# A change to a kernel

A Trainium2 kernel in raw Bass. Each change is traced through the code before it is run; then its result is given, and at the end why.

## The inputs

From the reference program:

~~~python
kernel_name = 'mk_adj_preln_d2_adj_r2_84d26c'
_drawn_inputs = setup_inputs
def setup_inputs(seed: int=0):
    np.random.seed(seed)
    _w = jnp.asarray
    def _rec_inputs():
        import jax
        import jax.numpy as jnp
        _gk = jax.random.key(seed)
        x = -0.0005207 + 1.001 * jax.random.normal(jax.random.fold_in(_gk, 1), (4096, 128), jnp.float32)
        _a = jax.random.bernoulli(jax.random.fold_in(_gk, 2), 0.00195312, (4096, 4096))
        _a = jnp.logical_or(_a, jnp.swapaxes(_a, -1, -2))
        _a = jnp.logical_or(_a, jnp.eye(4096, dtype=bool))
        adj = _a.astype(jnp.int32)
        return (x, adj)
    x, adj = _rec_inputs()
    def _L0_gnn_setup():
        import math
        import jax, jax.numpy as jnp
        import numpy as np
        N = 4096
        F_IN = 128
        F_OUT = 128
        key = jax.random.key(seed)
        ks = jax.random.split(key, 9)
        s = 1.0 / math.sqrt(F_IN)
        return {'x': jax.random.normal(ks[0], (N, F_IN), dtype=jnp.float32), 'adj': jax.random.randint(ks[1], (N, N), 0, 2, dtype=jnp.int32), 'Wq': jax.random.uniform(ks[2], (F_OUT, F_IN), jnp.float32, -s, s), 'bq': jax.random.uniform(ks[3], (F_OUT,), jnp.float32, -s, s), 'Wk': jax.random.uniform(ks[4], (F_OUT, F_IN), jnp.float32, -s, s), 'bk': jax.random.uniform(ks[5], (F_OUT,), jnp.float32, -s, s), 'Wv': jax.random.uniform(ks[6], (F_OUT, F_IN), jnp.float32, -s, s), 'bv': jax.random.uniform(ks[7], (F_OUT,), jnp.float32, -s, s)}
    _L0_gnn_all = _L0_gnn_setup()
    _L0_gnn_in = {k: v for k, v in _L0_gnn_all.items() if k in ('Wq', 'bq', 'Wk', 'bk', 'Wv', 'bv')}
    del _L0_gnn_all
    def _L1_gnn_setup():
        import jax, jax.numpy as jnp
        import numpy as np
        NEG_INF = -9000000000000000.0
        key = jax.random.key(seed)
        k1, k2, k3, k4 = jax.random.split(key, 4)
        N, F = (4096, 128)
        node = jax.random.normal(k1, (N, F), dtype=jnp.float32)
        adj = jax.random.randint(k2, (N, N), 0, 2, dtype=jnp.int32)
        W = jax.random.normal(k3, (F, F), dtype=jnp.float32) * (1.0 / np.sqrt(F))
        a = jax.random.normal(k4, (2 * F, 1), dtype=jnp.float32) * (1.0 / np.sqrt(F))
        return {'node': node, 'adj': adj, 'W': W, 'a': a}
    _L1_gnn_all = _L1_gnn_setup()
    _L1_gnn_in = {k: v for k, v in _L1_gnn_all.items() if k in ('W', 'a')}
    del _L1_gnn_all
    return {'x': x, 'adj': adj, 'L0_gnn_Wq': _L0_gnn_in['Wq'], 'L0_gnn_bq': _L0_gnn_in['bq'], 'L0_gnn_Wk': _L0_gnn_in['Wk'], 'L0_gnn_bk': _L0_gnn_in['bk'], 'L0_gnn_Wv': _L0_gnn_in['Wv'], 'L0_gnn_bv': _L0_gnn_in['bv'], 'L1_gnn_W': _L1_gnn_in['W'], 'L1_gnn_a': _L1_gnn_in['a']}
def setup_inputs(seed=0):
    import zlib
    import numpy as np
    out = dict(_drawn_inputs(seed))
    spreads = {}
    factors = {'L0_gnn_Wq': 5.81, 'L0_gnn_bq': 8.0, 'L0_gnn_Wk': 5.347, 'L0_gnn_bk': 8.0}
    for name, (base, spread) in spreads.items():
        noise = np.random.default_rng([zlib.crc32(name.encode()), seed]).standard_normal(out[name].shape)
        drawn = base * np.exp(spread * noise) if base else spread * noise
        out[name] = jnp.asarray(drawn.astype(out[name].dtype))
    for name, factor in factors.items():
        out[name] = (out[name] * factor).astype(out[name].dtype)
    return out
~~~

## The kernel

This version passes the check below. Parts that the changes do not touch are left out, as marked.

~~~python
from contextlib import ExitStack
import concourse.bass as bass
from concourse import mybir
DT = mybir.dt
F32, F32R, BF16, FP8, I32, U32, U16, U8 = DT.float32, DT.float32r, DT.bfloat16, DT.float8e4, DT.int32, DT.uint32, DT.uint16, DT.uint8
ALU = mybir.AluOpType
ACT = mybir.ActivationFunctionType
AX = mybir.AxisListType
N = 4096
D = 128
T = N // D
NC = T // 4
PART = 1024
NP = N // PART
NEG = -9000000000000000.0
# ... lines 16 to 21 left out
class Steps:
    def __init__(self, eng, sem, base=0):
        self.eng, self.sem, self.base, self.n = eng, sem, base, 0
    def mark(self, ins):
        self.n += 1
        ins.then_inc(self.sem, 1)
    def wait(self):
        self.eng.wait_ge(self.sem, self.base + self.n)
    def do(self, ins):
        self.mark(ins)
        self.wait()
def wait(eng, sem, value):
    if not isinstance(value, int) or value > 0:
        eng.wait_ge(sem, value)
def low_half(words):
    return words.bitcast(BF16)[:, 0::2]
def high_half(words):
    return words.bitcast(BF16)[:, 1::2]
def norm_and_project(nc, tag, ident, eps, x_sb, stats, xc, hT, hooks, jobs, job_sems, x_in=None):
    def sem(name):
        return ctx.enter_context(nc.semaphore(f"{tag}_{name}"))
# ... lines 43 to 45 left out
    with ExitStack() as ctx:
        var_ready, root_ready, inverse_ready, h_ready = (
            sem(n) for n in ("var_ready", "root_ready", "inverse_ready", "h_ready"))
        transposed, hT_ready = sem("transposed"), sem("hT_ready")
        product, (high_out, product_read) = sem("product"), job_sems
        own = sem("vector_steps")
# ... lines 52 to 56 left out
        bn, moments, root, rstd, shift = (stats[k] for k in ("bn", "moments", "root", "rstd", "shift"))
# ... lines 58 to 64 left out
        def _(act):
# ... lines 66 to 74 left out
            def normalise(c):
                act.wait_ge(inverse_ready, c + 1)
                for t in range(4 * c, 4 * c + 4):
                    last = nc.scalar.activation(xc[:, t, :], x_sb[:, t, :], ACT.Identity, bias=shift[:, t:t + 1],
                                                scale=rstd[:, t:t + 1])
# ... lines 80 to 102 left out
        def _(dve):
            steps = Steps(dve, own)
            hook("vector", dve, steps)
            def moments_of(c):
                dve.wait_ge(x_in[c], 16)
                for t in range(4 * c, 4 * c + 4):
                    last = nc.vector.bn_stats(bn[:, t, :], x_sb[:, t, :])
                steps.do(last)
                for t in range(4 * c, 4 * c + 4):
                    last = nc.vector.bn_aggr(moments[:, t, :], bn[:, t, :])
                last.then_inc(var_ready, 1)
            def all_moments():
# ... lines 115 to 117 left out
                nc.vector.tensor_tensor(mean, mean_e, mean_o, ALU.add)
                steps.do(nc.vector.tensor_tensor(var, m2_e, m2_o, ALU.add))
                nc.vector.scalar_tensor_tensor(out=root[:], in0=rstd[:], scalar=0.25, in1=rstd[:], op0=ALU.mult, op1=ALU.mult)
                steps.do(nc.vector.tensor_scalar(mean, mean, 0.5, None, ALU.mult))
                nc.vector.scalar_tensor_tensor(out=var, in0=var, scalar=1.0 / D, in1=root[:],
                                               op0=ALU.mult, op1=ALU.add).then_inc(var_ready, 1)
            def inverse(c):
                dve.wait_ge(root_ready, c + 1)
                cs = slice(4 * c, 4 * c + 4) if x_in else slice(0, T)
                steps.do(nc.vector.reciprocal(rstd[:, cs], root[:, cs]))
                if x_in:
                    nc.vector.scalar_tensor_tensor(out=shift[:, cs], in0=moments[:, cs, 0], scalar=-1.0, in1=rstd[:, cs],
                                                   op0=ALU.mult, op1=ALU.mult).then_inc(inverse_ready, 1)
            def normalise(c):
                for t in range(4 * c, 4 * c + 4):
                    last = nc.vector.tensor_scalar(xc[:, t, :], x_sb[:, t, :], moments[:, t, 0:1], rstd[:, t:t + 1],
                                                   ALU.subtract, ALU.mult)
                last.then_inc(h_ready, 1)
            if x_in:
                for c in range(2):
                    moments_of(c)
                    inverse(c)
                moments_of(2)
# ... lines 141 to 147 left out
            for c in range(NC):
                if x_in and c + 3 < NC:
                    moments_of(c + 3)
                if not x_in and c + 2 < NC:
                    normalise(c + 2)
                for j, job in enumerate(jobs):
# ... lines 154 to 159 left out
                    if x_in and j == 0 and c + 3 < NC:
# ... lines 161 to 163 left out
        def _(pe):
# ... lines 165 to 174 left out
            for c in range(NC):
                if c + 1 < NC:
# ... lines 177 to 184 left out
def build(nc, x, adj, wq, bq, wk, bk, wv, bv, w1, a1, out):
# ... lines 186 to 188 left out
    mask_dram = nc.dram_tensor("mask_bytes_dram", (NC, 4, D, N // 2), BF16).ap()
    with ExitStack() as whole:
        def sb(ctx, name, shape, dt):
            return ctx.enter_context(nc.sbuf_tensor(name, shape, dt))
        def pb(ctx, name, shape, dt=F32):
            return ctx.enter_context(nc.psum_tensor(name, shape, dt))
        def sem(name):
            return whole.enter_context(nc.semaphore(name))
# ... lines 197 to 203 left out
        x_sb = sb(whole, "x_sb", [D, T, D], F32)
        stats = dict(bn=sb(whole, "bn", [D, T, 6], F32), moments=sb(whole, "moments", [D, T, 2], F32),
                     root=sb(whole, "root", [D, T], F32), rstd=sb(whole, "rstd", [D, T], F32), shift=sb(whole, "shift", [D, T], F32))
        row_max = sb(whole, "row_max", [D, 4, NP], F32)
        neg_max = sb(whole, "neg_max", [D, 4], F32)
        row_sum = sb(whole, "row_sum", [D, 4, NP], F32)
        pool_gate = sb(whole, "pool_gate", [D, 5], F32)
        table_gate = sb(whole, "table_gate", [D, 3], F32)
        gate = sb(whole, "gate", [D, 4 * NP + 1], F32)
        inv_sum = sb(whole, "inv_sum", [D, 2], F32)
        const_ready, loaded, x_in = sem("const_ready"), sem("weights_loaded"), [sem(f"x_in{c}") for c in range(NC)]
        turn_done, turn_read = sem("weight_turned"), sem("turned_copied")
        extras_done, vectors_in = sem("extras_done"), sem("vectors_loaded")
        adj_in = [sem("adj_in_even"), sem("adj_in_odd")]
        words_in = [sem("words_in_even"), sem("words_in_odd")]
        def use_table(n, function):
            nc.scalar.activation(table_gate[:, n:n + 1], eps[:], function)
        with ExitStack() as first:
            k_hi = sb(first, "k_hi", [D, N], F32R)
            k_lo = sb(first, "k_lo", [D, N], F32R)
            q_hi = sb(first, "q_hi", [D, N], F32)
            q_lo = sb(first, "q_lo", [D, N], F32)
            v_parts = sb(first, "v_parts", [D, T, 2, D], BF16)
            adj_sb = [sb(first, f"adj_sb{i}", [D, N], I32) for i in range(2)]
            with ExitStack() as c1:
                xc = sb(c1, "xc", [D, T, D], F32)
                hT = sb(c1, "hT", [D, N], F32)
# ... lines 231 to 236 left out
                def load_x(sp):
                    for c in range(NC):
# ... lines 239 to 242 left out
                def constants(pool):
# ... lines 244 to 249 left out
                    for dst, src in vectors:
                        pool.dma_start(dst, src).then_inc(vectors_in, 16)
# ... lines 252 to 256 left out
                def load_weights(act):
                    act.wait_ge(const_ready, 1)
                    use_table(0, ACT.Sqrt)
                    for dst, src in weights:
                        act.dma_start(dst, src).then_inc(loaded, 16)
                def copy_turned(dve, steps):
                    dve.wait_ge(vectors_in, 16 * len(vectors))
                    nc.vector.tensor_scalar(bias[:, 2:3], bias[:, 0:1], float(D) ** -0.5, None, ALU.mult)
                    dve.wait_ge(turn_done, 1)
                    nc.vector.tensor_scalar(turned[0][:], pw[:, 0:D], float(D) ** -0.5, None, ALU.mult).then_inc(turn_read, 1)
# ... lines 267 to 280 left out
                def copy_extras(dve, steps):
# ... lines 282 to 284 left out
                    nc.vector.tensor_scalar(wa_rep[:], ident[:], 0.0, wa[:, 0:1], ALU.mult, ALU.add)
                def cols(c):
                    return slice(512 * c, 512 * c + 512)
# ... lines 288 to 293 left out
                def q_low(ps, c):
                    return nc.vector.scalar_tensor_tensor(out=q_lo[:, cols(c)], in0=ps[:], scalar=bias[:, 2:3],
                                                          in1=q_hi[:, cols(c)], op0=ALU.add, op1=ALU.subtract)
# ... lines 297 to 300 left out
                def k_low(ps, c):
                    return nc.vector.scalar_tensor_tensor(out=k_lo[:, cols(c)], in0=ps[:], scalar=bias[:, 1:2],
                                                          in1=k_hi[:, cols(c)].bitcast(F32), op0=ALU.add, op1=ALU.subtract)
                def v_product(ps, c):
                    for b in range(4):
                        last = nc.tensor.matmul(ps[:, D * b:D * b + D], hT[:, 512 * c + D * b:512 * c + D * b + D],
                                                turned[2][:], start=True, stop=True)
                    return last
                def v_high(ps, c):
                    return nc.scalar.activation(v_parts[:, 4 * c:4 * c + 4, 0, :], by_tile(ps), ACT.Copy)
                def v_low(ps, c):
                    return nc.vector.tensor_tensor(v_parts[:, 4 * c:4 * c + 4, 1, :], by_tile(ps),
                                                   v_parts[:, 4 * c:4 * c + 4, 0, :], ALU.subtract)
                norm_and_project(nc, "first", ident, eps, x_sb, stats, xc, hT,
                                 dict(sync=load_x, gpsimd=constants, scalar=load_weights, vector_early=copy_turned,
                                      tensor=constants_in, tensor_early=turn_weights, tensor_end=extras,
                                      vector_end=copy_extras),
                                 [(q_product, q_high, q_low), (k_product, k_high, k_low), (v_product, v_high, v_low)],
# ... lines 319 to 325 stand in the diff
            att_cut = sem("att_cut")
            own, pool_own = sem("vector_steps"), sem("pool_steps")
            gate_ready = sem("pool_gate_ready")
# ... lines 329 to 337 stand in the diff
                att_pos = sb(c2, "att_pos", [D, D], F32)
                att_neg = sb(c2, "att_neg", [D, D], F32)
                att_exp = sb(c2, "att_exp", [D, D], F32)
                ps_s = [pb(c2, f"ps_s{i}", [D, PART]) for i in range(2)]
                ps_t = [pb(c2, f"ps_t{i}", [D, 512]) for i in range(3)]
                ps_a = pb(c2, "ps_acc", [D, 2, D])
                mask_bytes = [sb(c2, f"mask_bytes{i}", [D, N], U8) for i in range(2)]
                block = c2.enter_context(nc.Block())
                def all_periods(eng, period):
                    for b in range(4):
                        period(0, b, 2)
                    with eng.Fori(1, NC - 1) as c:
                        for b in range(4):
                            period(c, b, 2)
                    for b in range(4):
                        period(NC - 1, b, min(3 - b, 2))
                @block.sync
                def _(sp):
                    def load(c, b):
                        wait(sp, bytes_ready, 4 * c + b - 1)
                        sp.dma_start(adj_sb[b % 2][:], adj_tiles[c, b // 2, b % 2]).then_inc(adj_in[b % 2], 16)
                    def store(c, b):
                        sp.wait_ge(bytes_ready, 4 * c + b + 1)
                        sp.dma_start(mask_dram[c, b], mask_bytes[b % 2][:].bitcast(BF16)).then_inc(m_stored[b % 2], 16)
                    load(0, 2)
                    store(0, 0)
                    load(0, 3)
                    store(0, 1)
                    with sp.Fori(1, NC) as c:
                        for b in range(4):
                            load(c, b)
                            store(c - 1 if b < 2 else c, (b + 2) % 4)
                    store(NC - 1, 2)
                    store(NC - 1, 3)
                    for b in range(2):
                        sp.wait_ge(m_stored[b], 16 * T // 2)
                @block.gpsimd
                def _(pool):
                    nc.gpsimd.memset(pool_gate[:, 0:1], 0.0).then_inc(gate_ready, 1)
                    pool.wait_ge(gate_ready, 1)
                    def make_bytes(c, b):
                        s = 4 * c + b
# ... lines 380 to 389 stand in the diff
                        steps.do(nc.gpsimd.tensor_tensor(att_exp[:], att_exp[:], ones[:], ALU.subtract))
# ... lines 391 to 404 stand in the diff
                def _(act):
                    def copy_q(t, par):
                        src = bass.ds(t * D, D) if not isinstance(t, int) else slice(t * D, t * D + D)
                        nc.scalar.activation(q_strip[par][:, 0, :], q_hi[:, src], ACT.Copy).then_inc(q_ready, 1)
                        nc.scalar.activation(q_strip[par][:, 1, :], q_lo[:, src], ACT.Copy).then_inc(q_ready, 1)
                    def exps(n, bn, k):
                        if k == 0:
                            act.wait_ge(max_ready, n + 1)
                        sc = scores[bn % 2][:, PART * k:PART * k + PART]
                        nc.scalar.activation(sc, sc, ACT.Exp, bias=neg_max[:, bn:bn + 1],
                                             accum_out=row_sum[:, bn, k:k + 1]).then_inc(exp_done, 1)
# ... lines 416 to 422 stand in the diff
                        nc.scalar.activation(acc_sb[:], ps_a[:], ACT.Copy).then_inc(acc_out, 1)
                    def elu_exp(s):
                        act.wait_ge(att_ready, s + 1)
                        wait(act, epi_done, s)
                        nc.scalar.activation(att_neg[:], att[:], ACT.Relu, scale=-1.0).then_inc(att_cut, 1)
                        nc.scalar.activation(att_pos[:], att[:], ACT.Relu)
                        act.wait_ge(att_cut, s + 1)
                        nc.scalar.activation(att_exp[:], att_neg[:], ACT.Exp, scale=-1.0).then_inc(att_exp_ready, 1)
                    copy_q(0, 0)
                    copy_q(1, 1)
                    for k in range(NP):
                        exps(0, 0, k)
# ... lines 435 to 466 stand in the diff
                        for k in ks:
                            wait(dve, t_done, 8 * (n - 2) + 2 * k + 2)
                            dve.wait_ge(s_ready, 4 * n + k + 1)
# ... lines 470 to 486 stand in the diff
                        steps.do(nc.vector.reciprocal(inv_sum[:, 1:2], inv_sum[:, 0:1]))
                        dve.wait_ge(acc_out, s + 1)
                        wait(dve, att_exp_ready, s)
                        wait(dve, epi_done, s)
                        steps.do(nc.vector.tensor_tensor(acc_sb[:, 0, :], acc_sb[:, 0, :], acc_sb[:, 1, :], ALU.add))
                        nc.vector.scalar_tensor_tensor(out=att[:], in0=acc_sb[:, 0, :], scalar=inv_sum[:, 1:2], in1=bv_rep[:],
                                                       op0=ALU.mult, op1=ALU.add).then_inc(att_ready, 1)
                    def moments_of(s):
                        last = s if isinstance(s, int) else bass.ds(s, 1)
                        xs, bn = x_sb[:, last], stats["bn"][:, last]
# ... lines 497 to 526 stand in the diff
                    dve.wait_ge(epi_done, T)
                    moments_of(T - 1)
                @block.tensor
                def _(pe):
                    def make_scores(n, bn, k):
                        if k == 0:
                            pe.wait_ge(q_ready, 2 * n + 2)
                        wait(pe, masked, 4 * n + k - 1)
                        q = q_strip[bn % 2]
                        for h in range(2):
                            col = slice(PART * k + 512 * h, PART * k + 512 * h + 512)
                            o = ps_s[k % 2][:, 512 * h:512 * h + 512]
                            nc.tensor.matmul(o, q[:, 0, :], k_hi[:, col], start=True, stop=False)
                            nc.tensor.matmul(o, q[:, 0, :], k_lo[:, col], start=False, stop=False)
                            last = nc.tensor.matmul(o, q[:, 1, :], k_hi[:, col], start=False, stop=True)
# ... lines 542 to 562 stand in the diff
                        make_scores(0, 0, k)
                    make_scores(1, 1, 0)
# ... lines 565 to 576 stand in the diff
                        times_v(s, 1)
                        if ahead == 2:
# ... lines 579 to 590 stand in the diff
                    all_periods(pe, period)
        with ExitStack() as second:
            h_sb = sb(second, "h_sb", [D, T, D], F32)
            s_col = sb(second, "s_col", [D, T, 2], F32)
            neg_s2 = sb(second, "neg_s2", [D, T], F32)
            s1_row = sb(second, "s1_row", [D, N], F32)
            v1 = [sb(second, f"v1_{i}", [D, T, D + 1], F32) for i in range(2)]
            h_sum = sb(second, "h_sum", [D, D], F32)
            top = sb(second, "top", [D, 2], F32)
            top_turned = sb(second, "top_turned", [2, 1], F32)
            top_diag = sb(second, "top_diag", [2, 2], F32)
            flag = sb(second, "flag", [D, 1], I32)
            big = [sb(second, f"big{i}", [D, N], U32) for i in range(4)]
            upper, lower = big[0:2], big[2:4]
            def by_key_tile(m, t, dt=FP8):
                return m[:].bitcast(dt).rearrange("w (s c i k) -> w s c i k", s=4, i=D, k=2)[:, :, t // 2, :, t % 2]
            def sign_bytes(par, src, t):
                return nc.scalar.activation(by_key_tile(lower[par], t), src.rearrange("p (s i) -> p s i", s=4), ACT.Sign,
                                            bias=s_col[:, t, 1:2], saturate=False)
            def compare_bytes(par, src, t):
                return nc.vector.tensor_scalar(by_key_tile(lower[par], t, U8), src.rearrange("p (s i) -> p s i", s=4),
                                               neg_s2[:, t:t + 1], 128.0, ALU.is_lt, ALU.mult)
            def load_mask(sp, g, b, par):
                dst = upper[par][:, PART * b:PART * b + PART].bitcast(BF16).rearrange("w (c i) -> w c i", i=D)
                sp.dma_start(dst, mask_dram[g, b], transpose=True).then_inc(words_in[par], 16)
            def scale_mask(par, b):
                up = upper[par][:, PART * b:PART * b + PART]
                return nc.vector.tensor_scalar(up, up, 3, None, ALU.logical_shift_left)
            def cut_lower(par, b):
                up, low = (m[par][:, PART * b:PART * b + PART] for m in (upper, lower))
                return nc.vector.scalar_tensor_tensor(out=low, in0=low, scalar=4, in1=up, op0=ALU.logical_shift_right,
                                                      op1=ALU.bitwise_and)
            def cut_upper(par, b):
                up, low = (m[par][:, PART * b:PART * b + PART] for m in (upper, lower))
                return nc.vector.tensor_tensor(up, up, low, ALU.bitwise_xor)
            signs_ready, scaled_ready, lower_ready, parts_ready = (
                sem("signs_ready"), sem("mask_scaled"), sem("lower_part_ready"), sem("mask_cut"))
            with ExitStack() as c3:
                hT2 = sb(c3, "hT2", [D, N], F32)
                hT_sum = sb(c3, "hT_sum", [D, NC], F32)
# ... lines 631 to 633 left out
                high_out, product_read = sem("second_high_out"), sem("second_product_read")
                top_ready, top_t, top_d, top_b = sem("top_ready"), sem("top_turned"), sem("top_diag_ready"), sem("top_spread")
# ... lines 636 to 648 left out
                def s_weights(ps, c):
                    s2 = ps[:, 1:8:2]
                    nc.scalar.activation(v1[0][:, 4 * c:4 * c + 4, D], s2, ACT.Exp)
                    nc.scalar.activation(v1[1][:, 4 * c:4 * c + 4, D], s2, ACT.Exp, scale=LEAK)
                    return nc.scalar.activation(s_col[:, 4 * c:4 * c + 4, :], ps[:, 0:8].rearrange("p (t k) -> p t k", k=2), ACT.Copy)
                def weigh(ps, c):
                    nc.vector.tensor_scalar(neg_s2[:, 4 * c:4 * c + 4], s_col[:, 4 * c:4 * c + 4, 1], -1.0, None, ALU.mult)
                    for i in range(2):
                        w = v1[i][:, 4 * c:4 * c + 4, D]
                        last = nc.vector.scalar_tensor_tensor(out=v1[i][:, 4 * c:4 * c + 4, 0:D], in0=chunk(h_sb, c), scalar=0.0,
                                                              in1=w.unsqueeze(2).to_broadcast([D, 4, D]),
                                                              op0=ALU.max, op1=ALU.mult)
# ... lines 661 to 663 left out
                def s1_copy(ps, c):
                    return nc.scalar.activation(s1_row[:, 512 * c:512 * c + 512], ps[:], ACT.Copy)
# ... lines 666 to 668 left out
                def first_signs(act, c):
# ... lines 670 to 672 left out
                    if c == NC - 1:
                        last.then_inc(signs_ready, 1)
                def split_words(pool):
                    for c in range(NC):
                        pool.wait_ge(product_read, JOBS * c + 1)
                        for i in range(2):
                            halves = v1[i][:, 4 * c:4 * c + 4, 0:D].bitcast(BF16)
                            nc.gpsimd.tensor_tensor(halves[:, :, 0::2], v1[i][:, 4 * c:4 * c + 4, 0:D], halves[:, :, 1::2],
                                                    ALU.subtract)
# ... lines 682 to 686 left out
                def hw_add(ps, c):
                    return nc.vector.tensor_tensor(chunk(x_sb, c), chunk(x_sb, c), ps[:].rearrange("p (t f) -> p t f", f=D), ALU.add)
                def find_top(dve, steps):
                    for i in range(2):
                        halves = v1[i][:, :, D:D + 1].bitcast(BF16)
                        nc.vector.tensor_tensor(halves[:, :, 0], v1[i][:, :, D], halves[:, :, 1], ALU.subtract)
                    steps.mark(nc.vector.tensor_reduce(out=hT_total[:], in_=hT_sum[:], axis=AX.X, op=ALU.add))
# ... lines 694 to 696 left out
                    nc.vector.tensor_scalar(hT_diag[:], ident[:], hT_total[:], None, ALU.mult).then_inc(top_ready, 1)
# ... lines 698 to 705 left out
                    nc.vector.tensor_scalar(top_diag[:], ident[0:2, 0:2], top_turned[:], None, ALU.mult).then_inc(top_d, 1)
# ... lines 707 to 722 left out
            prep_exp, ac_ready = sem("prep_exponents"), sem("ac_ready")
            row_copied, strip_done = sem("row_copied"), sem("strip_summed")
            sums_out, epi2, stored = sem("sums_out"), sem("result_ready"), [sem("even_results_stored"), sem("odd_results_stored")]
            own2 = sem("second_vector_steps")
            g_adj, g_mask, g_max, g_exp, g_split = (sem(f"g_{n}") for n in ("adj_in", "mask_ready", "max", "exp", "split"))
            g_t, g_pT, g_pv, g_acc, g_out, g_stored = (
                sem(f"g_{n}") for n in ("transposed", "pT_ready", "pv_done", "acc_out", "out_ready", "stored"))
            g_own, g_high, g_diag, g_spread = sem("g_vector_steps"), sem("g_h_high"), sem("g_s2_diag"), sem("g_s2_spread")
            g_s2 = sem("g_s2_row_ready")
            with ExitStack() as c4:
                ac = sb(c4, "ac", [D, 2, T], F32)
                scalar_gate = sb(c4, "scalar_gate", [D, 2], F32)
                z_top = sb(c4, "z_top", [D, T], F32)
# ... lines 736 to 745 left out
                ps_t = [pb(c4, f"g_ps_t{i}", [D, 512]) for i in range(2)]
                ps_a = pb(c4, "g_ps_acc", [D, 2, D])
                s2_row = s1_row
                acc_g = sums[0][:, 0].rearrange("p f k -> p (f k)")[:, 0:2 * D].rearrange("p (k f) -> p k f", k=2)
                scores = big[0][:].bitcast(F32)
                adj_g = big[1][:].bitcast(I32)
                mask_g = big[2][:, 0:N // 2].bitcast(BF16)
                pT_g = [big[2][:, N // 2 + 512 * i:N // 2 + 512 * i + 512].bitcast(F32) for i in range(2)]
# ... lines 754 to 757 left out
                def tile_of(m, s):
                    return m[:, s, :] if isinstance(s, int) else m[:, bass.ds(s, 1), :].rearrange("p o f -> p (o f)")
# ... lines 760 to 765 left out
                def blocks(eng, body):
                    body(0, 0)
                    body(1, 1)
                    with eng.Fori(1, NC // 2) as h:
# ... lines 770 to 772 left out
                def _(sp):
                    def fast(sp):
# ... lines 775 to 784 left out
                        with sp.Fori(1, NC // 2 - 1) as h:
                            body(2 * h, 0)
                            body(2 * h + 1, 1)
                        body(NC - 2, 0, False)
                        body(NC - 1, 1, False)
                        for b in range(2):
                            sp.wait_ge(stored[b], 16 * T // 2)
                    def general(sp):
                        def strip(c, b):
                            s = 4 * c + b
                            wait(sp, g_mask, s)
# ... lines 796 to 803 left out
                        sp.wait_ge(g_stored, 16 * T)
                    choose(sp, fast, general)
                @block.vector
                def _(dve):
                    def fast(dve):
# ... lines 809 to 814 left out
                        nc.vector.scalar_tensor_tensor(out=ac[:, 1, :], in0=s1, scalar=LEAK, in1=z_top[:],
                                                       op0=ALU.mult, op1=ALU.subtract).then_inc(prep_exp, 1)
                        first_steps = steps.n
                        def cut(g, par, b):
                            s = 4 * g + b
                            if b == 0:
                                dve.wait_ge(words_in[par], 64 * (g // 2 + 1) if isinstance(g, int) else 32 * g + (64 if par == 0 else 32))
# ... lines 822 to 830 left out
                        def result(g, par, b):
# ... lines 832 to 844 left out
                            wait(dve, stored[b % 2], 32 * g + 16 * (b // 2))
                            nc.vector.scalar_tensor_tensor(out=res[b % 2][:], in0=numer[:], scalar=recip[:], in1=tile_of(x_sb, s),
                                                           op0=ALU.mult, op1=ALU.add).then_inc(epi2, 1)
# ... lines 848 to 867 left out
                    def general(dve):
# ... lines 869 to 871 left out
                        for c in range(NC + 1):
                            if c < NC:
                                wait(dve, g_spread, c - 1)
# ... lines 875 to 883 left out
                        def strip(s):
                            steps = Steps(dve, g_own, G_STEPS * s)
                            dve.wait_ge(g_adj, 16 * s + 16)
                            src = adj_g.rearrange("p (g w k) -> p g k w", w=D, k=2)
                            nc.vector.tensor_scalar(mask_g.rearrange("p (g k w) -> p g k w", w=D, k=2), src,
                                                    0.0, NEG, ALU.is_le, ALU.mult).then_inc(g_mask, 1)
                            wait(dve, g_t, 8 * s)
# ... lines 891 to 896 left out
                            for k in range(NP):
                                part = slice(PART * k, PART * k + PART)
# ... lines 899 to 905 left out
                            nc.vector.tensor_tensor(low_half(scores), scores, high_half(scores), ALU.subtract).then_inc(g_split, 1)
                            steps.do(nc.vector.reciprocal(inv_sum[:, 1:2], row_sum[:, 0, 0:1]))
                            dve.wait_ge(g_acc, s + 1)
                            wait(dve, g_stored, 16 * s)
                            steps.do(nc.vector.tensor_tensor(numer[:], acc_g[:, 0], acc_g[:, 1], ALU.add))
                            nc.vector.scalar_tensor_tensor(out=res[0][:], in0=numer[:], scalar=inv_sum[:, 1:2], in1=tile_of(x_sb, s),
                                                           op0=ALU.mult, op1=ALU.add).then_inc(g_out, 1)
# ... lines 913 to 918 left out
                def _(act):
                    def fast(act):
# ... lines 921 to 923 left out
                        def copy_sums(g, par, b):
                            s = 4 * g + b
                            act.wait_ge(strip_done, s + 1)
                            wait(act, epi2, s - 7)
# ... lines 928 to 931 left out
                        def body(g, par, more=True):
                            if more:
                                act.wait_ge(signs_ready, g + 1)
                                src = (slice(512 * (g + 1), 512 * (g + 2)) if isinstance(g, int) else bass.ds(g * 512 + 512, 512))
                                nc.scalar.activation(s1_block[:], s1_row[:, src], ACT.Copy).then_inc(row_copied, 1)
                                act.wait_ge(row_copied, g + 1)
                                wait(act, strip_done, 4 * g)
# ... lines 939 to 953 left out
                    def general(act):
                        nc.scalar.activation(h_parts[:, :, 0, :], h_sb[:], ACT.Relu).then_inc(g_high, 1)
                        def strip(s):
# ... lines 957 to 959 left out
                            for j in range(NC):
                                act.wait_ge(g_t, 8 * s + j + 1)
                                wait(act, g_pv, 8 * s + j - 1)
                                nc.scalar.activation(pT_g[j % 2], ps_t[j % 2][:], ACT.Copy).then_inc(g_pT, 1)
                            act.wait_ge(g_pv, 8 * s + 8)
                            wait(act, g_out, s)
                            nc.scalar.activation(acc_g, ps_a[:], ACT.Copy).then_inc(g_acc, 1)
# ... lines 967 to 971 left out
                def _(pe):
                    def fast(pe):
                        def body(g, par):
                            for b in range(4):
                                s = 4 * g + b
                                pe.wait_ge(parts_ready, s + 1)
                                wait(pe, sums_out, s - 1)
# ... lines 979 to 987 left out
                    def general(pe):
                        for c in range(NC):
                            pe.wait_ge(g_diag, c + 1)
                            nc.tensor.matmul(ps_t[c % 2][:], ones[:], pT_g[c % 2], start=True, stop=True).then_inc(g_spread, 1)
                        pe.wait_ge(g_s2, 1)
                        def strip(s):
                            pe.wait_ge(g_split, s + 1)
                            wait(pe, g_acc, s)
                            for j in range(NC + 1):
                                if j < NC:
                                    wait(pe, g_pT, 8 * s + j - 1)
# ... lines 999 to 1002 left out
                                if j >= 1:
                                    pe.wait_ge(g_pT, 8 * s + j)
                                    for i in range(4):
                                        words = pT_g[(j - 1) % 2][:, D * i:D * i + D]
# ... lines 1007 to 1029 left out
~~~

## The check

Each version is built for the chip and then run in the instruction-level simulator with its race detector on. The run must end, and the outputs must be finite and agree with the reference within bounds. A version can fail by a data race, a semaphore race, a deadlock, NaN or inf, wrong values, a read of memory that it has not written, or a refusal by the build. The simulator fills memory that was never written with NaN and refuses most reads of bytes that still belong to an earlier tile.

## Change 1, to the kernel above

~~~diff
--- before.py
+++ after.py
@@ -319,7 +319,7 @@
                                  (sem("first_high_out"), sem("first_product_read")), x_in)
             mask_ready = sem("mask_ready")
             q_ready, s_ready, masked = sem("q_strip_ready"), sem("scores_ready"), sem("scores_masked")
-            max_ready, exp_done, split_done = sem("max_ready"), sem("exp_done"), sem("split_done")
+            max_ready, exp_done, low_ready = sem("max_ready"), sem("exp_done"), sem("pT_low_ready")
             t_done, pT_ready, pv_done = sem("p_transposed"), sem("pT_ready"), sem("pv_done")
             acc_out, att_ready, att_exp_ready, epi_done = (
                 sem("acc_out"), sem("att_ready"), sem("att_exp_ready"), sem("epilogue_done"))
@@ -329,9 +329,10 @@
             bytes_ready, m_stored = sem("mask_bytes_ready"), [sem("even_masks_stored"), sem("odd_masks_stored")]
             STEPS = 3
             with ExitStack() as c2:
-                mask = sb(c2, "mask_neg", [D, N], BF16)
+                mask = [sb(c2, f"mask_neg{i}", [D, N], BF16) for i in range(2)]
                 scores = [sb(c2, f"scores{i}", [D, N], F32) for i in range(2)]
-                pT = [sb(c2, f"pT{i}", [D, 512], F32) for i in range(4)]
+                pT_high = [sb(c2, f"pT_high{i}", [D, 512], BF16) for i in range(4)]
+                pT_low = [sb(c2, f"pT_low{i}", [D, 512], BF16) for i in range(4)]
                 q_strip = [sb(c2, f"q_strip{i}", [D, 2, D], F32R) for i in range(2)]
                 acc_sb = sb(c2, "acc_sb", [D, 2, D], F32)
                 att = sb(c2, "att", [D, D], F32)
@@ -380,10 +381,19 @@
                         pool.wait_ge(adj_in[b % 2], 32 * c + 16 * (b // 2 + 1))
                         if not (isinstance(c, int) and s < 2):
                             pool.wait_ge(m_stored[b % 2], 16 * (s // 2) if isinstance(s, int) else 32 * c + 16 * (b // 2))
-                            pool.wait_ge(mask_ready, s - 1)
                         if not isinstance(s, int):
                             nc.gpsimd.tensor_tensor(pool_gate[:, 1 + b:2 + b], pool_gate[:, 0:1], pool_gate[:, 0:1], ALU.add)
                         nc.gpsimd.tensor_scalar(mask_bytes[b % 2][:], adj_sb[b % 2][:], 1.0, 0.0, ALU.min, ALU.max).then_inc(bytes_ready, 1)
+                    def make_mask(c, b):
+                        s = 4 * c + b
+                        pool.wait_ge(bytes_ready, s + 1)
+                        if not (isinstance(c, int) and s < 2):
+                            pool.wait_ge(masked, 4 * (s - 2) + 4)
+                        if not isinstance(s, int):
+                            nc.gpsimd.tensor_tensor(pool_gate[:, 1 + b:2 + b], pool_gate[:, 0:1], pool_gate[:, 0:1], ALU.add)
+                        out = mask[b % 2][:].rearrange("p (g k w) -> p g k w", w=D, k=2)
+                        src = mask_bytes[b % 2][:].rearrange("p (g w k) -> p g k w", w=D, k=2)
+                        nc.gpsimd.tensor_scalar(out, src, -NEG, NEG, ALU.mult, ALU.add).then_inc(mask_ready, 1)
                     def add_elu(s):
                         steps = Steps(pool, pool_own, 2 * s)
                         pool.wait_ge(att_exp_ready, s + 1)
@@ -391,14 +401,19 @@
                         steps.do(nc.gpsimd.tensor_tensor(att_exp[:], att_exp[:], att_pos[:], ALU.add))
                         xs = x_sb[:, s, :] if isinstance(s, int) else x_sb[:, bass.ds(s, 1), :].rearrange("p o f -> p (o f)")
                         nc.gpsimd.tensor_tensor(xs, xs, att_exp[:], ALU.add).then_inc(epi_done, 1)
-                    for b in range(2):
+                    for b in range(3):
                         make_bytes(0, b)
+                        if b < 2:
+                            make_mask(0, b)
                     def period(c, b, ahead):
                         first = isinstance(c, int) and c == 0 and b == 0
+                        last = isinstance(c, int) and c == NC - 1
                         if not first:
                             add_elu(4 * c + b - 1)
-                        if ahead == 2:
-                            make_bytes(c + (b + 2) // 4, (b + 2) % 4)
+                        if not (last and b > 1):
+                            make_mask(c + (b + 2) // 4, (b + 2) % 4)
+                        if not (last and b > 0):
+                            make_bytes(c + (b + 3) // 4, (b + 3) % 4)
                     all_periods(pool, period)
                     add_elu(T - 1)
                 @block.scalar
@@ -416,7 +431,7 @@
                     def copy_pT(s, j):
                         act.wait_ge(t_done, 8 * s + j + 1)
                         wait(act, pv_done, 8 * s + j - 3)
-                        nc.scalar.activation(pT[j % 4][:], ps_t[j % 3][:], ACT.Copy).then_inc(pT_ready, 1)
+                        nc.scalar.activation(pT_high[j % 4][:], ps_t[j % 3][:], ACT.Copy).then_inc(pT_ready, 1)
                     def acc_copy(s):
                         act.wait_ge(pv_done, 8 * s + 8)
                         wait(act, att_ready, s)
@@ -435,32 +450,34 @@
                     def period(c, b, ahead):
                         s, bn = 4 * c + b, (b + 1) % 4
                         first = isinstance(c, int) and c == 0 and b == 0
+                        copy_pT(s, 0)
                         if not first:
                             acc_copy(s - 1)
                         if ahead == 2:
                             act.wait_ge(s_ready, 4 * s + 4)
                             copy_q(s + 2, b % 2)
-                        copy_pT(s, 0)
                         copy_pT(s, 1)
-                        for j in range(4):
-                            if ahead:
-                                exps(s + 1, bn, j)
-                            copy_pT(s, 2 + j)
+                        copy_pT(s, 2)
+                        copy_pT(s, 3)
+                        if ahead:
+                            exps(s + 1, bn, 0)
+                            exps(s + 1, bn, 1)
+                        copy_pT(s, 4)
+                        copy_pT(s, 5)
+                        if ahead:
+                            exps(s + 1, bn, 2)
+                        copy_pT(s, 6)
+                        if ahead:
+                            exps(s + 1, bn, 3)
+                        copy_pT(s, 7)
                         if not first:
                             elu_exp(s - 1)
-                        copy_pT(s, 6)
-                        copy_pT(s, 7)
                     all_periods(act, period)
                     acc_copy(T - 1)
                     elu_exp(T - 1)
                     use_table(1, ACT.Sqrt)
                 @block.vector
                 def _(dve):
-                    def make_mask(b, s):
-                        dve.wait_ge(bytes_ready, s + 1)
-                        src = mask_bytes[b % 2][:].rearrange("p (g w k) -> p g k w", w=D, k=2)
-                        nc.vector.tensor_scalar(mask[:].rearrange("p (g k w) -> p g k w", w=D, k=2), src,
-                                                -NEG, NEG, ALU.mult, ALU.add).then_inc(mask_ready, 1)
                     def add_mask(n, bn, ks):
                         if ks[0] == 0:
                             dve.wait_ge(mask_ready, n + 1)
@@ -470,17 +487,16 @@
                             nc.vector.memset(gate[:, NP * bn + k:NP * bn + k + 1], 0.0)
                             part = slice(PART * k, PART * k + PART)
                             nc.vector.tensor_tensor_reduce(
-                                out=scores[bn % 2][:, part], in0=ps_s[k % 2][:], in1=mask[:, part], scale=1.0,
+                                out=scores[bn % 2][:, part], in0=ps_s[k % 2][:], in1=mask[bn % 2][:, part], scale=1.0,
                                 scalar=LOWEST, op0=ALU.add, op1=ALU.max, accum_out=row_max[:, bn, k:k + 1]).then_inc(masked, 1)
                     def find_max(n, bn):
                         dve.wait_ge(masked, 4 * n + 4)
                         nc.vector.tensor_reduce(out=neg_max[:, bn:bn + 1], in_=row_max[:, bn, :], axis=AX.X,
                                                 op=ALU.max, negate=True).then_inc(max_ready, 1)
-                    def split(n, bn, ks=range(NP)):
-                        for k in ks:
-                            dve.wait_ge(exp_done, 4 * n + k + 1)
-                            sc = scores[bn % 2][:, PART * k:PART * k + PART]
-                            nc.vector.tensor_tensor(low_half(sc), sc, high_half(sc), ALU.subtract).then_inc(split_done, 1)
+                    def low_part(s, j):
+                        dve.wait_ge(pT_ready, 8 * s + j + 1)
+                        nc.vector.tensor_tensor(pT_low[j % 4][:], ps_t[j % 3][:], pT_high[j % 4][:],
+                                                ALU.subtract).then_inc(low_ready, 1)
                     def normalise(s, b):
                         steps = Steps(dve, own, STEPS * s)
                         steps.do(nc.vector.tensor_reduce(out=inv_sum[:, 0:1], in_=row_sum[:, b, :], axis=AX.X, op=ALU.add))
@@ -497,30 +513,33 @@
                         if not isinstance(s, int):
                             xs, bn = (m.rearrange("p o f -> p (o f)") for m in (xs, bn))
                         nc.vector.bn_stats(bn, xs)
-                    make_mask(0, 0)
                     add_mask(0, 0, (0, 1, 2, 3))
                     find_max(0, 0)
-                    make_mask(1, 1)
-                    split(0, 0, (0,))
-                    add_mask(1, 1, (0,))
-                    split(0, 0, (1,))
-                    add_mask(1, 1, (1,))
-                    split(0, 0, (2, 3))
+                    add_mask(1, 1, (0, 1))
                     def period(c, b, ahead):
                         s, bn = 4 * c + b, (b + 1) % 4
                         first = isinstance(c, int) and c == 0 and b == 0
+                        low_part(s, 0)
                         if ahead:
-                            add_mask(s + 1, bn, (2, 3))
+                            add_mask(s + 1, bn, (2,))
+                        low_part(s, 1)
+                        if ahead:
+                            add_mask(s + 1, bn, (3,))
                             find_max(s + 1, bn)
+                        low_part(s, 2)
+                        low_part(s, 3)
                         if not first:
                             normalise(s - 1, (b + 3) % 4)
-                            if not (isinstance(c, int) and s < 2):
-                                moments_of(s - 2)
                         if ahead == 2:
-                            make_mask(b, s + 2)
-                            add_mask(s + 2, (b + 2) % 4, (0, 1))
-                        if ahead:
-                            split(s + 1, bn)
+                            add_mask(s + 2, (b + 2) % 4, (0,))
+                        low_part(s, 4)
+                        low_part(s, 5)
+                        low_part(s, 6)
+                        if ahead == 2:
+                            add_mask(s + 2, (b + 2) % 4, (1,))
+                        low_part(s, 7)
+                        if not first and not (isinstance(c, int) and s < 2):
+                            moments_of(s - 2)
                     all_periods(dve, period)
                     normalise(T - 1, 3)
                     moments_of(T - 2)
@@ -542,21 +561,21 @@
                         last.then_inc(s_ready, 1)
                     def transpose(s, b, j):
                         if j % 2 == 0:
-                            pe.wait_ge(split_done, 4 * s + j // 2 + 1)
-                        wait(pe, pT_ready, 8 * s + (j - 2 if j >= 3 else (-1, 0, -2)[j]))
+                            pe.wait_ge(exp_done, 4 * s + j // 2 + 1)
+                        wait(pe, low_ready, 8 * s + (j - 2 if j >= 3 else (-1, 0, -2)[j]))
                         for i in range(4):
                             col = 512 * j + D * i
                             last = nc.tensor.transpose(ps_t[j % 3][:, D * i:D * i + D], scores[b % 2][:, col:col + D], ident[:])
                         last.then_inc(t_done, 1)
                     def times_v(s, j):
-                        pe.wait_ge(pT_ready, 8 * s + j + 1)
+                        pe.wait_ge(low_ready, 8 * s + j + 1)
                         if j == 0:
                             wait(pe, acc_out, s)
                         for i in range(4):
-                            words = pT[j % 4][:, D * i:D * i + D]
+                            part = slice(D * i, D * i + D)
                             t = 4 * j + i
-                            nc.tensor.matmul(ps_a[:], high_half(words), v_parts[:, t, :, :], start=(t == 0), stop=False)
-                            last = nc.tensor.matmul(ps_a[:, 0, :], low_half(words), v_parts[:, t, 0, :], start=False,
+                            nc.tensor.matmul(ps_a[:], pT_high[j % 4][:, part], v_parts[:, t, :, :], start=(t == 0), stop=False)
+                            last = nc.tensor.matmul(ps_a[:, 0, :], pT_low[j % 4][:, part], v_parts[:, t, 0, :], start=False,
                                                     stop=(t == T - 1))
                         last.then_inc(pv_done, 1)
                     for k in range(NP):
@@ -565,12 +584,12 @@
                     make_scores(1, 1, 1)
                     def period(c, b, ahead):
                         s, bn = 4 * c + b, (b + 1) % 4
+                        transpose(s, b, 0)
                         if ahead:
                             make_scores(s + 1, bn, 2)
-                        transpose(s, b, 0)
+                        transpose(s, b, 1)
                         if ahead:
                             make_scores(s + 1, bn, 3)
-                        transpose(s, b, 1)
                         transpose(s, b, 2)
                         times_v(s, 0)
                         transpose(s, b, 3)
@@ -579,12 +598,12 @@
                             make_scores(s + 2, (b + 2) % 4, 0)
                         transpose(s, b, 4)
                         times_v(s, 2)
-                        if ahead == 2:
-                            make_scores(s + 2, (b + 2) % 4, 1)
                         transpose(s, b, 5)
                         times_v(s, 3)
                         transpose(s, b, 6)
                         times_v(s, 4)
+                        if ahead == 2:
+                            make_scores(s + 2, (b + 2) % 4, 1)
                         transpose(s, b, 7)
                         for j in range(5, NC):
                             times_v(s, j)
~~~

### Trace

1. Hunks in order.
 - 319: `split_done` goes, `low_ready` comes.
 - 329: `mask` becomes two BF16 [128,4096] buffers. `pT` (four F32 [128,512]) becomes `pT_high` and `pT_low` (four BF16 each).
 - 380: Pool's `make_bytes` loses `pool.wait_ge(mask_ready, s - 1)`, and Pool gains `make_mask` (reads `mask_bytes`, writes `mask[b % 2]`, increments `mask_ready`).
 - 391: Pool's prologue makes bytes 0..2 and masks 0..1. Each period runs `add_elu(s-1)`, `make_mask(s+2)`, `make_bytes(s+3)`.
 - 416, 435: `copy_pT` writes `pT_high`. In the ACT period `elu_exp(s - 1)` moves behind `copy_pT(s, 7)`.
 - 470, 497: DVE loses `make_mask` and `split`, gains `low_part`, and gets a new order.
 - 542, 565, 579: PE transposes wait on `exp_done` and `low_ready`, `times_v` uses the two BF16 parts, and `make_scores` calls move.

2. Space. `mask` grows from 8 to 16 KiB. `pT` was 4 x 2 KiB, and the new parts are 8 x 1 KiB. Net growth is 8 KiB per partition. The large printed tensors alive here are `x_sb` 16, k/q 64, `v_parts` 16, `adj_sb` 32, `mask` 16, `scores` 32, pT parts 8, `mask_bytes` 8, `q_strip` 2, `acc_sb` 1 and four `att` tiles 2: 197 KiB, plus about 1.5 KiB of statistics. The Trainium skill's SBUF page puts about 208 KiB as usable on trn2. Lines 197-203 are left out, so the exact total cannot be formed; nothing printed exceeds the limit.

3. Operands. `low_part` takes `ps_t[j % 3][:]` from PSUM and `pT_high` from SBUF, one PSUM tensor input, with an SBUF output. Pool's `make_mask` touches only SBUF, with three free dims on each side. Byte 0 gives NEG and byte 1 gives 0, the same arithmetic as the removed DVE version. These are legal.

4. Is `ps_t` overwritten too early? `transpose(s,b,j)` waits `low_ready` at 8s-1, 8s, 8s-2 for j = 0, 1, 2, and at 8s+j-2 from j = 3. The earlier users of those tiles are j = 6, 7, 5 of s-1, and j-3. Their `low_part` counts are 8s-1, 8s, 8s-2 and 8s+j-2. They match exactly. ACT's read precedes `low_part` through `dve.wait_ge(pT_ready, 8 * s + j + 1)`, so the two readers do not meet in a bank.

5. Are the pT parts overwritten early? `copy_pT(s,j)` waits `pv_done` 8s+j-3, the count of `times_v` for j-4. `low_part(s,j)` follows that copy through `pT_ready`, so `pT_low[j % 4]` is also free. `times_v` waits `low_ready` 8s+j+1, which covers both parts.

6. Are mask buffers reused safely? `make_mask(s)` for s >= 2 waits `masked` 4(s-2)+4, which is all four parts of strip s-2, the last reader of `mask[s % 2]`. `make_bytes(s)` overwrites bytes read by `make_mask(s-2)` on the same Pool cores and partitions. Between them `make_mask(s-1)` has waited `bytes_ready` s, raised by a `make_bytes(s-1)` issued after `make_mask(s-2)`. No fault shows.

7. SP against the deeper lookahead. `load(0,2)` needs `bytes_ready` 1, and `store(0,0)` needs 1. `make_bytes(0,2)` then needs `adj_in[0]` 32 and `m_stored[0]` 16, which those two supply once the initial load (in left-out lines) has counted 16. In general `make_bytes(s+3)` needs a load gated by `bytes_ready` s+2 and a store gated by the same value, both already reached. No cycle there.

8. Which period must supply which mask? Pool's prologue takes `mask_ready` to 2. Pool period 0 skips `add_elu` and runs `make_mask(0,2)` after `masked` reaches 4, giving 3. Pool period 1 begins with `add_elu(4 * c + b - 1)`, that is `add_elu(0)`, and only afterwards runs `make_mask(0,3)`, giving 4.

9. DVE in period 0. After `low_part(0,3)`, `add_mask(2, 2, (0,))` waits `mask_ready` 3. Pool's period 0 supplies it after `masked` 4, reached by `add_mask(0, ...)` in the DVE prologue. No `add_elu` stands in front, so period 0 can go through.

10. DVE in period 1 (s = 1, b = 1, ahead = 2). The order is `low_part` 0, part 2 of strip 2, `low_part` 1, part 3, `find_max`, `low_part` 2 and 3, `normalise(0, 0)`, then `add_mask(s + 2, (b + 2) % 4, (0,))`. Its `ks[0] == 0` branch runs `dve.wait_ge(mask_ready, n + 1)` with n = 3, so DVE needs `mask_ready` 4. `low_part(1,4)` comes after this in DVE's program.

11. Can Pool deliver that fourth mask? `add_elu(0)` runs `pool.wait_ge(att_exp_ready, s + 1)`, value 1. The only increment of `att_exp_ready` printed is the last line of ACT's `elu_exp`. ACT's first call to it is `elu_exp(0)` in period 1, now placed after `copy_pT(s, 7)`.

12. Can ACT reach it? `copy_pT(1,7)` runs `act.wait_ge(t_done, 8 * s + j + 1)`, value 16. That count comes from `transpose(1, 1, 7)` on PE, which runs `wait(pe, low_ready, 8 * s + ...)` with j - 2 = 5: value 13. Period 0 gives 8 increments, and `low_part(1,0..3)` give 9..12. The thirteenth is `low_part(1,4)`.

13. The ring is therefore: DVE before `low_part(1,4)` waits on Pool's mask 3; Pool waits on ACT's `elu_exp(0)`; ACT waits on PE's `transpose(1,7)`; PE waits on DVE's `low_part(1,4)`. No other printed instruction increments any of the four semaphores to the needed value. In the code before the change, `elu_exp` stood before `copy_pT(s, 6)`, and transposes depended on `split_done` and ACT's own `pT_ready`, so this ring was absent.

14. Could another order open it? Each link is a blocking wait inside one engine's instruction stream. Reordering of weight loads on PE does not supply the missing `low_ready`. Nor does an earlier block stop period 1: `normalise(0, 0)` needs `acc_out` 1, which ACT's `acc_copy(0)` gives early in its period 1 after `pv_done` 8, from PE's period 0.

15. Remaining places. `moments_of(s - 2)` now sits at the period's end, after `normalise(s - 1)`, which waits `epi_done` s-1. That covers `add_elu(s-2)`. The last period skips masks for b > 1 and bytes for b > 0, so 32 of each are made.

16. Weighing. The buffer reuse counts close, and the riskiest value question, the new split in BF16 parts, is never reached. The cycle of steps 10-13 rests on printed lines alone and holds on every schedule in strip 1. The forecast is that all four engines stop there.

Verdict before the run: it deadlocks (chance of passing: 3 in 100).

### Result

The version deadlocked.

~~~text
DeadlockException: Deadlock detected!
simulate(): machine quiescent with 43 timeline(s) still parked — deadlock:
  core 0 I-1619: parked on SemWait { wait: SyncWait { sync_type: semaphore, id: 128, ant_name: Some("mask_ready"), wait_mode: sem_ge_imm, wait_value: Some(4), wait_reg: None }, receive_overhead_ns: 11 }
  core 0 I-2589: parked on SemWait { wait: SyncWait { sync_type: semaphore, id: 134, ant_name: Some("pT_low_ready"), wait_mode: sem_ge_imm, wait_value: Some(13), wait_reg: None }, receive_overhead_ns: 29 }
~~~

## Trying a fix

Steps 10 to 13 found it: `mask_ready` 4 is DVE's wait in `add_mask(3, 3, (0,))`, `pT_low_ready` 13 is PE's in `transpose(1, 1, 7)`. Two of 43 parked timelines are printed. Mask 3 must not wait behind `add_elu(0)`; Pool's period is mended because the mask needs nothing from it.

~~~diff
--- before.py
+++ after.py
@@ -409,10 +409,10 @@
                         first = isinstance(c, int) and c == 0 and b == 0
                         last = isinstance(c, int) and c == NC - 1
-                        if not first:
-                            add_elu(4 * c + b - 1)
                         if not (last and b > 1):
                             make_mask(c + (b + 2) // 4, (b + 2) % 4)
                         if not (last and b > 0):
                             make_bytes(c + (b + 3) // 4, (b + 3) % 4)
+                        if not first:
+                            add_elu(4 * c + b - 1)
                     all_periods(pool, period)
                     add_elu(T - 1)
~~~

In period s Pool's mask s+2 now needs only `masked` 4s+4 and `bytes_ready` s+3, both reached earlier, and `add_elu(s-2)` from the period before. DVE passes to `low_part(s, 4)`, PE to transpose 7 and ACT to `elu_exp(s - 1)`. `normalise(s-1)` still finds `epi_done` s-1. The order of masks against bytes is unchanged, so buffer reuse holds. The risk left is a value or race fault that the deadlock hid, which the printed counts do not show. Chance of passing: 87 in 100.

The patched version passed the check.

The run confirms that moving `add_elu` behind the mask and the bytes ends the deadlock; the patched version was not run on a chip. It cures the fault. The ELU add of strip s-1 now also stands behind `make_bytes(s+3)` and its DMA waits. Mask 3 could also stay behind `add_elu(0)` if ACT ran `elu_exp(s - 1)` ahead of `copy_pT(s, 7)`, since `normalise(s - 1)` precedes DVE's wait for the mask; that was not run. The cause misplaces PE's wait: `times_v(1, 4)`, with `8 * s + j + 1`, parks first, before `transpose(1, 1, 7)`.

## Why change 1 failed

An in-order stream must not put work that a consumer needs behind a wait that only a later instruction of that consumer can release. The rule comes from the code's waits; the Trainium skill's page on hangs names an unsatisfiable set of semaphore waits as a cause, so a chip would hang too (not run). Before the change, transposes needed `split_done`, raised a period earlier, so ACT reached its ELU without later DVE work. The bytes that DVE's `make_mask` awaited already stood behind `add_elu` on Pool then, so what closed the ring was PE's new waits on `low_ready` together with `elu_exp` behind `copy_pT(s, 7)`.

The trace in hindsight. Steps 10, 11 and 13 hold and decided it. Step 12 has the right count but passes over the `times_v` call at which PE stops first; the ring is the same. Step 2's space total and step 7's initial load rested on left-out lines; the program was built and simulated, which settles the space for the check. The trace left the BF16 split's values as unreached; the patched version, which keeps that split, settles them for the check. The trace named no second fault, and the run showed none.

To carry over. When a change moves work to another in-order stream, reorders a stream or gives a wait another producer, list every wait standing ahead of the work that a consumer needs, and follow each one through the other engines to see whether it needs an instruction that the consumer issues after its own wait.
